# A change to a kernel

A Trainium2 kernel in Tile for eight cores. Each change is traced through the code before it is run; then its result is given, and at the end why.

## The inputs

From the reference program:

~~~python
kernel_name = 'mk_conv_preact_d1_conv_nhwc64_5c4015'
_drawn_inputs = setup_float32
def setup_float32(seed: int = 0):
    np.random.seed(seed)
    _w = jnp.asarray
    def _rec_inputs():
        import jax
        import jax.numpy as jnp
        _gk = jax.random.key(0)
        x = -0.0004039 + 1 * jax.random.normal(jax.random.fold_in(_gk, 1), (1, 512, 384, 64), jnp.float32)
        return x
    x = _rec_inputs()
    def _L0_conv_setup():
        import jax, jax.numpy as jnp
        import numpy as np
        INF = 1000000000.0
        EPS = 1e-05
        def layer_norm(x, g, b):
            mu = jnp.mean(x, axis=-1, keepdims=True)
            var = jnp.mean(jnp.square(x - mu), axis=-1, keepdims=True)
            return (x - mu) * jax.lax.rsqrt(var + EPS) * g + b
        key = jax.random.key(0)
        ks = jax.random.split(key, 12)
        B, S, N = (1, 512, 384)
        c_in, c_hid, c_z, H = (64, 32, 128, 8)
        d = c_hid * H
        sc = lambda fan: 1.0 / np.sqrt(fan)
        return {'m': jax.random.normal(ks[0], (B, S, N, c_in), jnp.float32), 'z': jax.random.normal(ks[1], (B, N, N, c_z), jnp.float32), 'mask': jnp.ones((B, N, N), jnp.float32), 'gamma_m': jnp.ones((c_in,), jnp.float32), 'beta_m': jnp.zeros((c_in,), jnp.float32), 'gamma_z': jnp.ones((c_z,), jnp.float32), 'beta_z': jnp.zeros((c_z,), jnp.float32), 'w_z': jax.random.normal(ks[2], (c_z, H), jnp.float32) * sc(c_z), 'b_z': jnp.zeros((H,), jnp.float32), 'w_v': jax.random.normal(ks[3], (c_in, d), jnp.float32) * sc(c_in), 'b_v': jnp.zeros((d,), jnp.float32), 'w_g': jax.random.normal(ks[4], (c_in, d), jnp.float32) * sc(c_in), 'b_g': jnp.zeros((d,), jnp.float32), 'w_o': jax.random.normal(ks[5], (d, c_in), jnp.float32) * sc(d), 'b_o': jnp.zeros((c_in,), jnp.float32)}
    _L0_conv_all = _L0_conv_setup()
    _L0_conv_in = {k: v for k, v in _L0_conv_all.items() if k in ('z', 'mask', 'gamma_m', 'beta_m', 'gamma_z', 'beta_z', 'w_z', 'b_z', 'w_v', 'b_v', 'w_g', 'b_g', 'w_o', 'b_o', )}
    del _L0_conv_all
    return {
        "x": x,
        "L0_conv_z": _L0_conv_in["z"],
        "L0_conv_mask": _L0_conv_in["mask"],
        "L0_conv_gamma_m": _L0_conv_in["gamma_m"],
        "L0_conv_beta_m": _L0_conv_in["beta_m"],
        "L0_conv_gamma_z": _L0_conv_in["gamma_z"],
        "L0_conv_beta_z": _L0_conv_in["beta_z"],
        "L0_conv_w_z": _L0_conv_in["w_z"],
        "L0_conv_b_z": _L0_conv_in["b_z"],
        "L0_conv_w_v": _L0_conv_in["w_v"],
        "L0_conv_b_v": _L0_conv_in["b_v"],
        "L0_conv_w_g": _L0_conv_in["w_g"],
        "L0_conv_b_g": _L0_conv_in["b_g"],
        "L0_conv_w_o": _L0_conv_in["w_o"],
        "L0_conv_b_o": _L0_conv_in["b_o"],
    }
def setup_float32(seed=0):
    import zlib
    import numpy as np
    out = dict(_drawn_inputs(seed))
    spreads = {'L0_conv_gamma_m': (1.0, 0.6),
     'L0_conv_beta_m': (0.0, 0.1),
     'L0_conv_gamma_z': (1.0, 0.6),
     'L0_conv_beta_z': (0.0, 2.0),
     'L0_conv_b_z': (0.0, 2.0),
     'L0_conv_b_v': (0.0, 0.1),
     'L0_conv_b_g': (0.0, 2.0),
     'L0_conv_b_o': (0.0, 0.1)}
    factors = {}
    for name, (base, spread) in spreads.items():
        noise = np.random.default_rng([zlib.crc32(name.encode()), seed]).standard_normal(out[name].shape)
        drawn = base * np.exp(spread * noise) if base else spread * noise
        out[name] = jnp.asarray(drawn.astype(out[name].dtype))
    for name, factor in factors.items():
        out[name] = (out[name] * factor).astype(out[name].dtype)
    return out
def setup_inputs():
    return {k: jnp.asarray(v).astype(jnp.bfloat16) for k, v in setup_float32(0).items()}
~~~

## The kernel

This version passes the check below. Parts that the changes do not touch are left out, as marked.

~~~python
from contextlib import ExitStack
import ml_dtypes
import numpy as np
from concourse import mybir
from concourse.libnrt import ArmIdentity
from concourse.replica_groups import get_dma_mask_from_physical
BF = mybir.dt.bfloat16
F32 = mybir.dt.float32
I32 = mybir.dt.int32
ET = mybir.EngineType
AF = mybir.ActivationFunctionType
OP = mybir.AluOpType
AX = mybir.AxisListType
S = 64
N = 384
NQ = 48
H = 8
CHUNKS = [4] * 10 + [2] * 12
VBUFS = 6
LOOKAHEAD = 2
RBS = {10: 2, 18: 3}
EARLY = 2
GRAM = (0, 3)
BNC = [u for u in range(8) if u not in GRAM]
NOSYNC = mybir.DependencyInfo(mybir.DependencyClass.NoSync, mybir.DependencyReason.DATA)
def input_shard_spec():
    c = ("core_a", "core_b", "hbm")
    return {
        "x": (None, c, None, None),
        "L0_conv_z": (None, c, None, None),
        "L0_conv_mask": (None, c, None),
    }
class Plan:
    LAT = 0.15
    def __init__(self, rings):
        self.ops, self.rings = [], {r: (n, []) for r, n in rings.items()}
    def op(self, prio, engs, fn, deps=(), takes=None, at=0.0):
        o = {"prio": prio, "engs": engs, "fn": fn, "deps": list(deps), "takes": takes, "users": [], "end": None, "at": at, "n": len(self.ops)}
        self.ops.append(o)
        return o
    def use(self, holder, *ops):
        holder["users"] += ops
    def run(self, tune=()):
        for n, p, e in tune:
            o = self.ops[n]
            o["prio"] = p
            if e:
                o["engs"] = {e: o["engs"][e]}
        free, todo, order = {}, list(self.ops), []
        while todo:
            cand = []
            for o in todo:
                if any(d["end"] is None for d in o["deps"]):
                    continue
                t = max([o["at"]] + [d["end"] + (0.0 if "PE" in o["engs"] and "PE" in d["engs"] else self.LAT) for d in o["deps"]])
                if o["takes"]:
                    n, held = self.rings[o["takes"]]
                    if len(held) >= n:
                        old = held[-n]
                        if any(u["end"] is None for u in old["users"]):
                            continue
                        t = max([t] + [u["end"] + self.LAT for u in old["users"]])
                e, d = min(o["engs"].items(), key=lambda ed: max(t, free.get(ed[0], 0.0)) + ed[1])
                cand.append((max(t, free.get(e, 0.0)), o, e, d))
            assert cand, "no operation can start"
            t0 = min(c[0] for c in cand)
            e0 = min((c for c in cand if c[0] <= t0 + 1e-9), key=lambda c: c[1]["prio"])[2]
            t, o, e, d = min((c for c in cand if c[2] == e0 and c[0] <= t0 + 0.1), key=lambda c: (c[1]["prio"], c[1]["n"]))
            o["end"] = free[e] = t + d
            if o["takes"]:
                self.rings[o["takes"]][1].append(o)
            todo.remove(o)
            order.append((t, len(order), o, e))
        for t, _, o, e in sorted(order, key=lambda r: r[:2]):
            o["fn"](e)
TUNE = ()
def _arm_of_logical():
    return {a.logical: a for a in (ArmIdentity(k, n=128) for k in range(128))}
def kernel(tc, ins, outs):
    nc = tc.nc
    out = outs[0]
    x = ins["x"]
    z = ins["L0_conv_z"]
    mask = ins["L0_conv_mask"]
    arms = _arm_of_logical()
    P64 = np.eye(64) - 1.0 / 64
    P128 = np.eye(128) - 1.0 / 128
    idx = np.arange(128)
    grp = ((idx[:, None] % 64) // 2 == (idx[None, :] % 64) // 2) / 32.0
    pbd = np.kron(np.eye(2), P64)
    pdup = np.concatenate([np.concatenate([P64, P64], 1)] * 2, 0)
    cf = np.concatenate([P128, grp, pbd, pdup], 1).astype(np.float32)
    hot = np.zeros((128, 2, 32))
    for par in range(2):
# ... lines 95 to 108 left out
    with ExitStack() as st:
        cp = st.enter_context(tc.sbuf_pool(name="consts", bufs=1))
# ... lines 111 to 118 left out
        def bank(name, dt=F32, w=512):
            return psM.tile([128, w], dt, tag="m1", name=name)
        def accbank(name):
            return psC.tile([128, 512], F32, tag="acc", name=name)
        def bank2(name, dt=F32, w=512):
            return psB.tile([128, 2, w], dt, tag="b2", name=name)
        def vtile(name):
            return vp.tile([128, 3072], BF, tag="v", name=name)
        def col(name):
            return ins["L0_conv_" + name][:].rearrange("(p o) -> p o", o=1)
        nc.scalar.preload_act_table_set("natural_log_exp_and_others")
        identt = cp.tile([128, 128], BF, name="ident")
        nc.gpsimd.memset(identt[:], 0.0)
        nc.gpsimd.affine_select(out=identt[:], in_=identt[:], compare_op=OP.not_equal, fill=1.0, base=0,
                                pattern=[[-1, 128]], channel_multiplier=1)
        ident = identt[:]
        XC = 8
        xa = []
        for i in range(S // XC):
            t = big.tile([96, XC * 256], BF, tag=f"xa{i}", name="xa")
            nc.sync.dma_start(out=t[:].rearrange("p (s f) -> p s f", s=XC),
                              in_=x[0, i * XC:(i + 1) * XC].rearrange("s (p j) c -> p s (j c)", j=4))
            xa.append(t[:].rearrange("p (s j c) -> p s j c", s=XC, j=4))
        vecs = cp.tile([128, 9], BF, name="vecs")
        wz = cp.tile([128, 8], BF, name="wz")
        wvg = cp.tile([64, 512], BF, name="wvg")
        wo = cp.tile([128, 2, 64], BF, name="wo")
        bo = cp.tile([128, 64], BF, name="bo")
        mk = cp.tile([128, 3, N], BF, name="mk")
        cfs = cp.tile([128, 512], F32, name="cfs")
        cbs = cp.tile([128, cb.shape[1]], BF, name="cbs")
# ... lines 150 to 164 left out
        pdupm = cfs[:, 384:512]
        hots = cbs[:, 0:64].rearrange("p (s m) -> p s m", s=2)
        onesz_s = cbs[:, 64:192].rearrange("p (s m) -> p s m", s=4)
        spreads = cbs[:, 192:704].rearrange("p (a u m) -> p a u m", a=2, u=2)
        stats_all = cp.tile([128, 8, 2], F32, name="stats_all")
        w_all = big.tile([128, 3, 8, 3, H, 16], BF, name="w_all")
        stag = [nc.dram_tensor(f"stag{i}", [8, sc, 128, 192], BF, kind="Internal") for i, sc in enumerate(CHUNKS)]
        cc = st.enter_context(tc.collective(
            replica_groups=[list(range(8))],
            shared_outs=[stats_all[:]] + [w_all[:, g_] for g_ in range(3)] + [t[:] for t in stag],
            sems=4 + len(CHUNKS)))
        zts = [vtile("zt") for _ in range(6)]
        def zload(c8):
            nc.sync.dma_start(out=zts[c8][:].rearrange("p (q f) -> p q f", q=8),
                              in_=z[0, c8 * 8:c8 * 8 + 8].rearrange("q (p j) c -> p q (j c)", j=3))
        for c8 in range(6):
            zload(c8)
        for g_ in range(3):
            for t_ in range(4):
                nc.sync.dma_start(out=mk[32 * t_:32 * t_ + 32, g_, :],
                                  in_=mask[0, 16 * g_:16 * g_ + 16, :].rearrange("(s t o) k -> t s o k", t=4, o=1)[t_].to_broadcast([4, 8, N]))
        st.enter_context(tc.manual_schedule(engines={ET.PE, ET.Activation, ET.DVE, ET.Pool, ET.SP}))
        eps = cp.tile([128, 1], F32, name="eps")
        nc.vector.memset(eps[:], 1e-5)
        vf = cp.tile([128, 9], F32, name="vf")
        gwz = cp.tile([128, 8], F32, name="gwz")
        wzp = cp.tile([128, 4, 32], BF, name="wzp")
        nc.gpsimd.memset(wzp[:], 0.0)
        wzr = cp.tile([128, 16, 8], BF, name="wzr")
        bz = cp.tile([128, 1], F32, name="bz")
        mt = cp.tile([128, 3, N], F32, name="mt")
        gwm = cp.tile([64, 512], F32, name="gwm")
        wc = cp.tile([128, 512], F32, name="wc")
        b0 = cp.tile([128, 4], F32, name="b0")
        def setup_pool(e):
            nc.gpsimd.tensor_copy(out=vf[:, 2:3], in_=vecs[:, 2:3])
            nc.gpsimd.tensor_copy(out=vf[0:64, 0:1], in_=vecs[0:64, 0:1])
            nc.gpsimd.tensor_scalar(out=gwz[:], in0=wz[:], scalar1=vf[:, 2:3], scalar2=None, op0=OP.mult)
            nc.gpsimd.tensor_scalar(out=gwm[:], in0=wvg[:], scalar1=vf[0:64, 0:1], scalar2=None, op0=OP.mult)
            nc.gpsimd.tensor_copy(out=wzr[:], in_=wz[:].rearrange("p (o h) -> p o h", o=1).to_broadcast([128, 16, 8]))
        tl = {}
        def setup_pe(e):
            ps = tl["ps"] = bank("psmall")
            nc.tensor.matmul(ps[:, 0:8], p128, gwz[:], start=True, stop=True)
            nc.tensor.matmul(ps[:, 8:9], wzr[:].rearrange("p t h -> p (t h)"), vecs[:, 3:4], start=True, stop=True)
            for b_ in range(4):
                nc.tensor.matmul(ps[:, 16 + b_:17 + b_], wvg[:, 128 * b_:128 * b_ + 128], vecs[0:64, 1:2], start=True, stop=True)
        def setup_evac(e):
            ps = tl["ps"]
            for s_ in range(4):
                nc.vector.tensor_copy(out=wzp[:, s_, 8 * s_:8 * s_ + 8], in_=ps[:, 0:8])
            nc.vector.tensor_tensor(out=bz[:], in0=ps[:, 8:9], in1=vecs[:, 8:9], op=OP.add)
            nc.vector.tensor_tensor(out=b0[:], in0=ps[:, 16:20], in1=vecs[:, 4:8], op=OP.add)
        def setup_wc(e):
            tl["pwc"] = bank("pwc")
            nc.tensor.matmul(tl["pwc"][:, :], pdupm[0:64, :], gwm[:], start=True, stop=True)
        def setup_wc2(e):
            nc.scalar.copy(out=wc[:], in_=tl["pwc"][:])
        def setup_mask(g_):
            def f(e):
                nc.gpsimd.tensor_scalar(out=mt[:, g_, :], in0=mk[:, g_, :], scalar1=-1.0, scalar2=1e9, op0=OP.add, op1=OP.mult)
            return f
        xT = big.tile([128, 32, N], BF, name="xT")
        bst = cp.tile([128, 4 * len(BNC), 6], F32, name="bst")
        warm = accbank("warm")
        gsr = cp.tile([128, 64], F32, name="gsr")
        gacc = cp.tile([128, 2], F32, name="gacc")
        gcol = cp.tile([128, 1], F32, name="gcol")
        gjunk = cp.tile([128, 128], BF, name="gjunk")
        one32 = cp.tile([96, 32], BF, name="one32")
        nc.gpsimd.memset(one32[:], 1.0)
        nc.gpsimd.memset(gacc[:], 0.0)
        nc.gpsimd.memset(gcol[:], 1.0 / (32 * 32 * N))
        def xtrans(u4):
            def f(e):
                pt = tl["xt", u4] = bank2("xt", BF, 1024)
                for uu in range(4):
                    for j in range(4):
                        for par in range(2):
                            o_ = (uu % 2) * 384 + j * 96
                            nc.tensor.transpose(pt[64 * par:64 * par + 64, uu // 2, o_:o_ + 96], xa[u4][:, 2 * uu + par, j, :], ident[0:96, 0:96])
                if u4 < 7:
                    nc.tensor.matmul(warm[:, 0:512], ident[0:96, :], xa[u4][:, 0:2, :, :].rearrange("p s j c -> p (s j c)"), start=True, stop=True)
            return f
        def xevac(u4):
            def f(e):
                pt, u0 = tl["xt", u4], u4 * 4
                nc.scalar.copy(out=xT[:, u0:u0 + 2, :].rearrange("p u (n j) -> p u j n", j=4),
                               in_=pt[:, 0, 0:768].rearrange("p (u j n) -> p u j n", u=2, j=4))
                nc.scalar.copy(out=xT[:, u0 + 2, :].rearrange("p (n j) -> p j n", j=4),
                               in_=pt[:, 1, 0:384].rearrange("p (j n) -> p j n", j=4))
                dst = xT[:, u0 + 3, :].rearrange("p (n j) -> p j n", j=4)
                src = pt[:, 1, 384:768].rearrange("p (j n) -> p j n", j=4)
                nc.scalar.copy(out=dst, in_=src)
            return f
        def xstat(u4):
            i0 = 4 * BNC.index(u4)
            def f(e):
                for uu in range(4):
                    nc.vector.bn_stats(out=bst[:, i0 + uu, :], in_=xT[:, u4 * 4 + uu, :])
            return f
        def gram(u4):
            def f(e):
                if u4 == GRAM[0]:
                    tl["gram"] = accbank("gram")
                for s_ in range(XC):
                    for jj in range(2):
                        v = xa[u4][:, s_, 2 * jj:2 * jj + 2, :].rearrange("p j c -> p (j c)")
                        nc.tensor.matmul(tl["gram"][:, 0:128], v, v, start=(u4 == GRAM[0] and s_ + jj == 0), stop=(u4 == GRAM[-1] and s_ + jj == XC))
            return f
        def gsum(u4):
            def f(e):
                if u4 == GRAM[0]:
                    tl["gsum"] = accbank("gsum")
                for t_ in range(4):
                    nc.tensor.matmul(tl["gsum"][32 * t_:32 * t_ + 32, 0:512], one32[:],
                                     xa[u4][:, 2 * t_:2 * t_ + 2, :, :].rearrange("p s j c -> p (s j c)"), start=(u4 == GRAM[0]), stop=(u4 == GRAM[-1]))
            return f
        def gred(e):
            nc.vector.tensor_reduce(out=gsr[:], in_=tl["gsum"][:, 0:512].rearrange("p (a c) -> p c a", c=64), axis=AX.X, op=OP.add)
        def gtot(e):
            tl["gt"] = bank("gt")
            nc.tensor.matmul(tl["gt"][0:64, 0:1], gsr[:], gcol[:], start=True, stop=True)
        def gdiag(e):
            nc.vector.scalar_tensor_tensor(out=gjunk[:], in0=tl["gram"][:, 0:128], scalar=1.0 / (32 * N), in1=ident,
                                           op0=OP.mult, op1=OP.mult, accum_out=gacc[:, 1:2])
        def gcopy(e):
            nc.vector.tensor_copy(out=gacc[0:64, 0:1], in_=tl["gt"][0:64, 0:1])
        mv = cp.tile([128, 2], F32, name="mv")
        mine = cp.tile([128, 2], F32, name="mine")
        def xmine(e):
            nc.vector.bn_aggr(out=mv[:], in_=bst[:].rearrange("p a b -> p (a b)"))
            nc.vector.scalar_tensor_tensor(out=mv[:, 1:2], in0=mv[:, 0:1], scalar=mv[:, 0:1], in1=mv[:, 1:2], op0=OP.mult, op1=OP.add)
            nc.vector.scalar_tensor_tensor(out=mine[:], in0=mv[:], scalar=len(BNC) / 8, in1=gacc[:], op0=OP.mult, op1=OP.add)
        def xsend(e):
            i1 = cc.remote_dma_broadcast_einops(stats_all[:], mine[:], remote_sem=cc.sems[0], repeat="R p f -> S p R f")
            cc.wait_inc(cc.sems[0], i1, acquire=[stats_all[:]])
            nc.gpsimd.dma_start(out=wo[:], in_=ins["L0_conv_w_o"][:, :].rearrange("(g p) c -> p g c", g=2))
            nc.gpsimd.dma_start(out=bo[:], in_=ins["L0_conv_b_o"][:].rearrange("(o c) -> o c", o=1).to_broadcast([128, 64]))
        ssum = cp.tile([128, 2], F32, name="ssum")
        gst = cp.tile([128, 6], F32, name="gst")
        gsd = cp.tile([128, 1], F32, name="gsd")
        w1 = cp.tile([128, 64], BF, name="w1")
        bvec = cp.tile([128, 1], F32, name="bvec")
        weff = cp.tile([128, 512], BF, name="weff")
        negm, rgn = gst[:, 2:3], gst[:, 4:5]
        x2 = []
        def x2_load():
            for i in range(S // XC):
                t = big.tile([128, XC * 192], BF, tag=f"xa{i}", name="x2")
                if i == 0:
                    nc.vector.tensor_copy(out=t[0:1, 0:1], in_=ssum[0:1, 0:1])
                nc.sync.dma_start(out=t[:].rearrange("p (s f) -> p s f", s=XC),
                                  in_=x[0, i * XC:(i + 1) * XC].rearrange("s (p j) c -> p s (j c)", j=3))
                x2.append(t[:].rearrange("p (s f) -> p s f", s=XC))
        def gn1(e):
            nc.vector.tensor_reduce(out=ssum[:], in_=stats_all[:].rearrange("p r f -> p f r"), axis=AX.X, op=OP.add)
            x2_load()
        def gn2(e):
            pg = tl["pg"] = bank("pg")
            nc.tensor.matmul(pg[:, 0:2], grpm, ssum[:], start=True, stop=True)
        def gn3(e):
            nc.vector.tensor_copy(out=gst[:, 0:2], in_=tl["pg"][:, 0:2])
            nc.vector.tensor_scalar(out=gst[:, 2:3], in0=gst[:, 0:1], scalar1=-1.0, scalar2=None, op0=OP.mult)
            nc.vector.scalar_tensor_tensor(out=gst[:, 3:4], in0=gst[:, 2:3], scalar=gst[:, 0:1], in1=gst[:, 1:2], op0=OP.mult, op1=OP.add)
        def gn4(e):
            nc.scalar.activation(out=gsd[:], in_=gst[:, 3:4], func=AF.Ln, bias=eps[:])
            nc.scalar.activation(out=gst[:, 4:5], in_=gsd[:], func=AF.Exp, scale=-0.5)
        def gn5(e):
            nc.vector.tensor_tensor(out=gst[:, 5:6], in0=gst[:, 2:3], in1=gst[:, 4:5], op=OP.mult)
            nc.vector.tensor_scalar(out=w1[:], in0=pdupm[:, 0:64], scalar1=rgn, scalar2=None, op0=OP.mult)
        def gn6(e):
            pbs = tl["pbs"] = bank("pbs")
            nc.tensor.matmul(pbs[:, 0:1], pbdm, gst[:, 5:6], start=True, stop=True)
        def gn7(e):
            nc.vector.tensor_copy(out=bvec[:], in_=tl["pbs"][:, 0:1])
        def gn8(e):
            nc.vector.tensor_scalar(out=weff[:], in0=wc[:], scalar1=rgn, scalar2=None, op0=OP.mult)
        vq = {}
        rstds = [lp.tile([128, N], BF, tag=f"rstd{mg}", bufs=1, name="rstd") for mg in range(EARLY)]
        def ln_xc(m):
            def f(e):
                xc = tl["xc", m] = bank2("xc")
                for uh in range(2):
                    for par in range(2):
                        nc.tensor.matmul(xc[64 * uh:64 * uh + 64, par, 0:N], w1[64 * par:64 * par + 64, :],
                                         xT[64 * par:64 * par + 64, 2 * m + uh, :], start=True, stop=True)
            return f
        def ln_sq(m):
            def f(e):
                sq = tl["sq", m] = lp.tile([128, 2, N], BF, name="sq", bufs=7)
                nc.scalar.activation(out=sq[:], in_=tl["xc", m][:, :, 0:N], func=AF.Square, bias=bvec[:])
            return f
        def ln_var(mg):
            def f(e):
                va = tl["va", mg] = bank("va")
                for par in range(2):
                    for mi in range(4):
                        nc.tensor.matmul(va[32 * mi:32 * mi + 32, 0:N], hots[:, par, :], tl["sq", 4 * mg + mi][:, par, :], start=(par == 0), stop=(par == 1))
            return f
        def ln_rstd(mg):
            def f(e):
                lnv = lp.tile([128, N], F32, name="lnv", bufs=1)
                nc.scalar.activation(out=lnv[:], in_=tl["va", mg][:, 0:N], func=AF.Ln, bias=eps[:])
                nc.scalar.activation(out=rstds[mg][:], in_=lnv[:], func=AF.Exp, scale=-0.5)
            return f
        def ln_bc(m):
            mg, mi = m // 4, m % 4
            hf = 64 * (mi // 2)
            bc = tl["bc", m] = bank2("bc")
            for uh in range(2):
                nc.tensor.matmul(bc[:, uh, 0:N], spreads[hf:hf + 64, mi % 2, uh, :], rstds[mg][hf:hf + 64, :], start=True, stop=True)
        def ln_mul(m):
            xs = xT[:, 2 * m:2 * m + 2, :]
            nc.vector.scalar_tensor_tensor(out=xs, in0=xs, scalar=negm, in1=tl["bc", m][:, :, 0:N], op0=OP.add, op1=OP.mult)
        newton = []
        def ln_units(mg):
            us = []
            for mi in range(4):
                us.append(lambda m=4 * mg + mi: (ln_xc(m)(0), ln_sq(m)(0)))
            d = {}
            def fin():
                ln_var(mg)(0)
                va = lp.tile([128, N], F32, tag="lnv", name="nva", bufs=1)
                nc.scalar.activation(out=va[:], in_=tl["va", mg][:, 0:N], func=AF.Identity, bias=eps[:])
                for k in ("nvc", "nyc", "ntc"):
                    d[k] = lp.tile([128, 48], F32, name=k, bufs=1)
                for mi in range(4):
                    nc.gpsimd.dma_start(out=d["nvc"][32 * mi:32 * mi + 32, :],
                                        in_=va[32 * mi:32 * mi + 4, :].rearrange("p (s f) -> p s f", s=8))
                newton.extend([lambda: None] * 5 + [steps, store])
            def steps():
                va, ya, ta = d["nvc"], d["nyc"], d["ntc"]
                rs = d["nrc"] = lp.tile([128, 48], BF, name="nrc", bufs=1)
                nc.gpsimd.tensor_scalar(out=ya[:].bitcast(I32), in0=va[:].bitcast(I32), scalar1=-0.5, scalar2=float(0x5F3759DF),
                                        op0=OP.mult, op1=OP.add)
                for it in range(2):
                    nc.gpsimd.tensor_tensor(out=ta[:], in0=ya[:], in1=ya[:], op=OP.mult)
                    nc.gpsimd.tensor_tensor(out=ta[:], in0=ta[:], in1=va[:], op=OP.mult)
                    nc.gpsimd.tensor_scalar(out=ta[:], in0=ta[:], scalar1=-0.5, scalar2=1.5, op0=OP.mult, op1=OP.add)
                    nc.gpsimd.tensor_tensor(out=ya[:] if it < 1 else rs[:], in0=ya[:], in1=ta[:], op=OP.mult)
            def store():
                rsd[mg] = tc.dram_tile([16, N], BF, name=f"rsd{mg}")
                nc.gpsimd.dma_start(out=rsd[mg][:].rearrange("r (s f) -> (r s) f", s=8), in_=d["nrc"][:])
            return us + [fin]
        def v_mm(m, half):
            if m not in vq:
                vq[m] = vtile("v")[:].rearrange("p (b i d) -> p b i d", b=2, i=6)
            pv = tl["pv", m, half] = bank2("pv")
            for a in range(2):
                i = half * 2 + a
                uh, kt = i // 3, i % 3
                for par in range(2):
                    nc.tensor.matmul(pv[:, par, a * 256:a * 256 + 256],
                                     xT[64 * par:64 * par + 64, 2 * m + uh, kt * 128:kt * 128 + 128],
                                     weff[64 * par:64 * par + 64, 0:256], start=True, stop=True)
        def v_evac(m, half, e="ACT"):
            dst = vq[m][:, :, half * 2:half * 2 + 2, :].rearrange("p b a d -> p b (a d)")
            pv = tl["pv", m, half]
            if e == "DVE":
                nc.vector.tensor_copy(out=dst, in_=pv[:])
            else:
                nc.scalar.copy(out=dst, in_=pv[:])
        rbs = {}
        rsd = {}
        def rb_store(mg):
            rsd[mg] = tc.dram_tile([128, N], BF, name=f"rsd{mg}")
            nc.sync.dma_start(out=rsd[mg][:], in_=rstds[mg][:])
        def rb_load(m):
            rb = rbs[m] = gp.tile([128, 2, N], BF, name="rb", bufs=7)
            r = (32 if m // 4 < EARLY else 4) * (m % 4)
            nc.sync.dma_start(out=rb[:].rearrange("p u n -> p (u n)"),
                              in_=rsd[m // 4][r:r + 4, :].rearrange("(a o u) n -> a o (u n)", a=2, o=1).to_broadcast([2, 64, 2 * N]))
        def shift(m):
            xs = xT[:, 2 * m:2 * m + 2, :]
            nc.gpsimd.tensor_scalar(out=xs, in0=xs, scalar1=negm, scalar2=None, op0=OP.add)
        def lnmul(m):
            xs = xT[:, 2 * m:2 * m + 2, :]
            nc.vector.tensor_tensor(out=xs, in0=xs, in1=rbs.pop(m)[:], op=OP.mult)
        def v_part(m, half):
            v_mm(m, half)
            v_evac(m, half, "ACT" if half else "DVE")
        def vunits(m):
            return [lambda: lnmul(m)] + [lambda h_=h_: v_part(m, h_) for h_ in range(3)]
        wmine = [cp.tile([128, 3, H, 16], BF, name=f"wmine{g_}") for g_ in range(3)]
# ... lines 450 to 452 left out
        zTs, sqz, accs, lgt = {}, {}, {}, {}
        def ztrans(c):
            def f(e):
                zt = zts[c // 2][:].rearrange("p (q j c) -> p q j c", q=8, j=3)
                pz = tl["pz", c] = bank2("pz", BF, 1024)
                for q_ in range(4):
                    for j in range(3):
                        o_ = (q_ % 2) * 384 + j * 128
                        nc.tensor.transpose(pz[:, q_ // 2, o_:o_ + 128], zt[:, (c % 2) * 4 + q_, j, :], ident)
            return f
        def zcopy(c):
            def f(e):
                zTs[c] = zp.tile([128, 4, N], BF, name="zT")
                dst, src = zTs[c][:].rearrange("p (a b) n -> p a (b n)", a=2), tl["pz", c][:, :, 0:768]
                if e == "DVE":
                    nc.vector.tensor_copy(out=dst, in_=src)
                else:
                    nc.scalar.copy(out=dst, in_=src)
            return f
        def zsquare(c):
            def f(e):
                sqz[c] = zp.tile([128, 4, N], BF, name="sqz", bufs=4)
                if e == "ACT":
                    nc.scalar.activation(out=sqz[c][:], in_=zTs[c][:], func=AF.Square)
                else:
                    eng = nc.vector if e == "DVE" else nc.gpsimd
                    eng.tensor_tensor(out=sqz[c][:], in0=zTs[c][:], in1=zTs[c][:], op=OP.mult)
            return f
        def zmm(which, c):
            def f(e):
                g_, c4 = c // 4, c % 4
                for w_ in which:
                    if c4 == 0:
                        accs[w_, g_] = accbank("z" + w_)
                    lhs, rhs = {"l": (wzp, zTs), "m": (onesz_s, zTs), "e": (onesz_s, sqz)}[w_]
                    for t_ in range(4):
                        nc.tensor.matmul(accs[w_, g_][32 * t_:32 * t_ + 32, 0:N], lhs[:, c4, :], rhs[c][:, t_, :], start=(c4 == 0), stop=(c4 == 3))
            return f
        softc = {}
        def soft(g_):
            d = {}
            def zs_t(k, tag=None, w=N, dt=F32):
                d[k] = zs.tile([128, w], dt, tag=tag or k, name=k)
                return d[k]
            def m2(e):
                nc.scalar.activation(out=zs_t("m2")[:], in_=accs["m", g_][:, 0:N], func=AF.Square)
            def va(e):
                nc.vector.tensor_tensor(out=zs_t("zva")[:], in0=accs["e", g_][:, 0:N], in1=d["m2"][:], op=OP.subtract)
            def ln(e):
                nc.scalar.activation(out=zs_t("sdz", "m2")[:], in_=d["zva"][:], func=AF.Ln, bias=eps[:])
            def rz(e):
                nc.scalar.activation(out=zs_t("rz", "zva")[:], in_=d["sdz"][:], func=AF.Exp, scale=-0.5)
            def plc(e):
                zs_t("lgc")
                if e == "ACT":
                    nc.scalar.copy(out=d["lgc"][:], in_=accs["l", g_][:, 0:N])
                else:
                    nc.vector.tensor_copy(out=d["lgc"][:], in_=accs["l", g_][:, 0:N])
            def lg(e):
                nc.vector.tensor_tensor(out=zs_t("lg")[:], in0=d["lgc"][:], in1=d["rz"][:], op=OP.mult)
            def lg2(e):
                nc.vector.scalar_tensor_tensor(out=zs_t("lg2")[:], in0=d["lg"][:], scalar=bz[:], in1=mt[:, g_, :].rearrange("p (n j) -> p j n", j=3),
                                               op0=OP.add, op1=OP.add)
            def nmx(e):
                nc.vector.tensor_reduce(out=zs_t("nmx", w=1)[:], in_=d["lg2"][:], axis=AX.X, op=OP.max, negate=True)
            def ex(e):
                zs_t("ex", dt=BF)
                zs_t("sm", w=1)
                nc.scalar.activation(out=d["ex"][:].rearrange("p (n j) -> p j n", j=3), in_=d["lg2"][:].rearrange("p (j n) -> p j n", j=3), func=AF.Exp, bias=d["nmx"][:], accum_out=d["sm"][:])
            def wn(e):
                nc.vector.reciprocal(out=zs_t("rs", w=1)[:], in_=d["sm"][:])
                nc.vector.tensor_scalar(out=zs_t("dg", w=128, dt=BF)[:], in0=ident, scalar1=d["rs"][:], scalar2=None, op0=OP.mult)
            def pw(e):
                d["pw"] = bank("pw")
                for kt in range(3):
                    nc.tensor.matmul(d["pw"][:, kt * 128:kt * 128 + 128], d["ex"][:, kt * 128:kt * 128 + 128], d["dg"][:], start=True, stop=True)
            def wm(e):
                for kt in range(3):
                    nc.vector.tensor_copy(
                        out=wmine[g_][:, kt].rearrange("p h (s t) -> p t s h", t=4),
                        in_=d["pw"][:, kt * 128:kt * 128 + 128].rearrange("p (t s h) -> p t s h", t=4, s=4))
            def bcast(e):
                n_ = cc.remote_dma_broadcast_einops(
                    w_all[:, g_].rearrange("p r a b c -> p r (a b c)"), wmine[g_][:].rearrange("p a b c -> p (a b c)"),
                    remote_sem=cc.sems[1 + g_], repeat="R p f -> S p R f")
                cc.wait_inc(cc.sems[1 + g_], n_, acquire=[w_all[:, g_]])
            softc[g_] = plc
            return [("ACT", .37, m2), ("DVE", .47, va), ("ACT", .51, ln), ("ACT", .41, rz), ("DVE", .47, lg), ("DVE", .40, lg2),
                    ("DVE", .47, nmx), ("ACT", .60, ex), ("DVE", .30, wn), ("PE", .28, pw), ("DVE", .60, wm), ("POOL", .40, bcast)]
        gts = {}
        def gate_mm(pr, hg):
            if pr not in gts:
                gts[pr] = gp.tile([128, 2, 2, N], BF, name="g", bufs=3)
            pgt = tl["pgt", pr, hg] = bank2("pgt")
            for par in range(2):
                nc.tensor.matmul(pgt[:, par, 0:N], weff[64 * par:64 * par + 64, 256 + 128 * hg:384 + 128 * hg],
                                 xT[64 * par:64 * par + 64, pr, :], start=True, stop=True)
        def gate_act(pr, hg):
            nc.scalar.activation(out=gts[pr][:, hg], in_=tl["pgt", pr, hg][:, :, 0:N], func=AF.Sigmoid, bias=b0[:, 2 + hg:3 + hg])
        plan = Plan({"b2": 2, "m1": 1, "acc": 3, "zT": 4, "sqz": 4, "sq": 7})
        P, U = plan.op, plan.use
        spool = P(1, {"POOL": 1.5}, setup_pool, at=13.0)
        xs_, xe_, xtr_ = [], [], []
        for u4 in range(8):
            t_ = P(0, {"PE": 1.6}, xtrans(u4), at=3.4 + 1.2 * u4, takes="b2")
            xtr_.append(t_)
            e_ = P(0, {"ACT": 1.45}, xevac(u4), [t_])
            U(t_, e_)
            xe_.append(e_)
            if u4 in BNC:
                xs_.append(P(0, {"DVE": 0.47 * 4}, xstat(u4), [e_]))
        g_ = []
        for u4 in GRAM:
            g_.append(P(0.05, {"PE": 1.1}, gram(u4), g_[-2:-1], at=3.6 + 1.2 * u4))
            g_.append(P(0.05, {"PE": 0.3}, gsum(u4), g_[-2:-1], at=3.6 + 1.2 * u4))
        gd_ = P(0.1, {"DVE": 0.28}, gdiag, g_[-2:-1])
        gr_ = P(0.1, {"DVE": 0.65}, gred, g_[-1:])
        gt_ = P(0.1, {"PE": 0.1}, gtot, [gr_], takes="m1")
        gc_ = P(0.1, {"DVE": 0.1}, gcopy, [gt_])
        U(gt_, gc_)
        xm = P(0, {"DVE": 0.5}, xmine, xs_ + [gd_, gc_])
        xsnd = P(0, {"POOL": 2.0}, xsend, [xm])
        spe = P(1, {"PE": 0.3}, setup_pe, [spool], takes="m1", at=14.0)
        sev = P(1, {"DVE": 0.5}, setup_evac, [spe])
        U(spe, sev)
        smask = [P(0.9, {"POOL": 0.4}, setup_mask(g_), at=26.0) for g_ in range(3)]
        a_ = P(0.95, {"PE": 1.2}, setup_wc, [sev], takes="m1", at=15.0)
        swc = P(0.95, {"ACT": 0.48}, setup_wc2, [a_, xe_[7]])
        U(a_, swc)
        E_, zl_, zt_all = {}, {}, []
        for c in range(12):
            t_ = P(1, {"PE": 0.9}, ztrans(c), [xe_[min(7, 4 + c)]] ,
                   takes="b2", at=[17, 19.4, 21.8, 24.2, 26.6, 29.0][c // 2])
            zt_all.append(t_)
            c_ = P(1, {"DVE": 0.87, "ACT": 1.35}, zcopy(c), [t_], takes="zT")
            U(t_, c_)
            q_ = P(1.1, {"ACT": 1.39, "DVE": 0.88, "POOL": 3.06}, zsquare(c), [c_], takes="sqz")
            g_ = c // 4
            pre = [E_[4 * g_ - 1], softs[g_ - 1]["plc"], softs[g_ - 1]["m2"]] if c % 4 == 0 and c else [xtr_[-1], gd_]
            epre = [softs[g_ - 1]["va"]] if c % 4 == 0 and c else [gr_]
            if c % 4:
                pre = [l_]
            l_ = P(1.2, {"PE": 0.55}, zmm("lm", c), [c_, sev] + pre)
            E_[c] = P(1.3, {"PE": 0.3}, zmm("e", c), [q_, l_] + ([E_[c - 1]] if c % 4 else epre))
            U(c_, q_, l_)
            U(q_, E_[c])
            if c == 0:
                softs = {}
            if c % 4 == 3:
                steps = soft(g_)
                pc_ = P(0.4, {"DVE": 0.47, "ACT": 0.42}, softc[g_], [l_])
                prev, named = [l_], {"plc": pc_}
                for k_, (eng, dur, fn) in enumerate(steps):
                    extra = {1: [E_[c]], 4: [pc_], 5: [smask[g_]]}.get(k_, [])
                    o_ = P(0.5, {eng: dur}, fn, prev + extra, takes="m1" if eng == "PE" else None)
                    if eng == "DVE" and k_ == 10:
                        U(pw_, o_)
                    if eng == "PE":
                        pw_ = o_
                    named[fn.__name__] = o_
                    prev = [o_]
                softs[g_] = named
        g1 = P(0.6, {"DVE": 0.17}, gn1, [xsnd], at=30.5)
        g2 = P(0.6, {"PE": 0.1}, gn2, [g1], takes="m1")
        g3 = P(0.6, {"DVE": 0.6}, gn3, [g2])
        U(g2, g3)
        g4 = P(0.6, {"ACT": 0.5}, gn4, [g3])
        g5 = P(0.6, {"DVE": 0.3}, gn5, [g4])
        g6 = P(0.6, {"PE": 0.1}, gn6, [g5], takes="m1")
        g7 = P(0.6, {"DVE": 0.1}, gn7, [g6])
        U(g6, g7)
        g8 = P(0.7, {"DVE": 0.4}, gn8, [g4, swc])
        rs_ = []
        for mg in range(EARLY):
            sq_ = []
            for mi in range(4):
                m = 4 * mg + mi
                x_ = P(2 + mg, {"PE": 0.35}, ln_xc(m), [g5], takes="b2")
                q_ = P(2 + mg, {"ACT": 0.79}, ln_sq(m), [x_, g7], takes="sq")
                U(x_, q_)
                sq_.append(q_)
                if m >= LOOKAHEAD:
                    P(4, {"POOL": 2.2}, lambda e, m=m: shift(m), [x_])
            v_ = P(2 + mg, {"PE": 0.6}, ln_var(mg), sq_, takes="m1")
            for q_ in sq_:
                U(q_, v_)
            r_ = P(2 + mg, {"ACT": 0.88}, ln_rstd(mg), [v_])
            U(v_, r_)
            rs_.append(r_)
        nets = [P(0, {"NET": 2.6}, lambda e: None, [softs[g_]["bcast"]]) for g_ in range(3)]
        netw = nets[2]
        tab = P(4.6, {"ACT": 1.28}, lambda e: nc.scalar.preload_act_table_set("sigmoid_and_others"), rs_ + [softs[g_]["ex"] for g_ in range(3)])
        evs = []
        for m in range(LOOKAHEAD):
            b_ = P(4.5 + m / 8, {"PE": 0.5}, lambda e, m=m: ln_bc(m), [rs_[m // 4]], takes="b2")
            x_ = P(4.5 + m / 8, {"DVE": 0.93}, lambda e, m=m: ln_mul(m), [b_])
            U(b_, x_)
            for h_ in range(3):
                a_ = P(4.5 + m / 8, {"PE": 0.4}, lambda e, m=m, h_=h_: v_mm(m, h_), [x_, g8, zt_all[2 * m + 1]], takes="b2")
                c_ = P(4.5 + m / 8, {"ACT": 0.91, "DVE": 1.1}, lambda e, m=m, h_=h_: v_evac(m, h_, e), [a_])
                U(a_, c_)
                evs.append(c_)
            if m == 0:
                gt_ = []
                for hg in range(2):
                    a_ = P(4.6, {"PE": 0.3}, lambda e, hg=hg: gate_mm(0, hg), [x_, g8], takes="b2")
                    gt_.append(P(4.6, {"ACT": 0.8}, lambda e, hg=hg: gate_act(0, hg), [a_, tab]))
                    U(a_, gt_[-1])
        first = P(0, {"PE": 0.01}, lambda e: None, [netw] + evs[:3] + gt_[:1])
        plan.run(TUNE)
        zst.close()
        ps0.close()
        psA = st.enter_context(tc.psum_pool(name="psA", bufs=4))
        def bank(name):
            return psA.tile([128, 512], F32, tag="a1", name=name)
        ap = st.enter_context(tc.sbuf_pool(name="ap", bufs=2))
        def send(ch, ost):
            sc = CHUNKS[ch]
            s0 = sum(CHUNKS[:ch])
            for arm in tc.SwitchCoreId([ET.Pool, ET.SP], n=128):
                r = arm.logical % 8
                root = arms[arm.logical - r]
                if r != 0:
                    cc.remote_dma(stag[ch][r].rearrange("s p f -> p s f"), ost[:],
                                  remote_sem=cc.sems[4 + ch], pid=root.pa.pnc, routing_id=root.pa.rid,
                                  dma_engine_mask=get_dma_mask_from_physical(arm.pa.phys, root.pa.phys))
                else:
                    cc.wait_entry_barrier(synchronizes=[stag[ch][:]])
                    n = sum(get_dma_mask_from_physical(arms[arm.logical + k].pa.phys, arm.pa.phys).bit_count() for k in range(1, 8))
# ... lines 682 to 686 left out
        ogs = {}
        state = {"ch": 0, "left": CHUNKS[0], "ost": None}
        pending = []
        def gate(pr, hg):
            if pr < 32:
                gate_mm(pr, hg)
                gate_act(pr, hg)
        def attend(pr, par, hg):
            m, uh = pr // 2, pr % 2
            if par == 0 and hg == 0:
                ogs[pr] = ap.tile([128, 2, 2, N], BF, name="og")
            pa = bank("pa")
            for kt in range(3):
                for hl in range(4):
                    h = hg * 4 + hl
                    nc.tensor.matmul(pa[32 * hl:32 * hl + 32, 0:N].rearrange("p (r g q) -> p r g q", r=8, g=3),
                                     vq[m][:, par, uh * 3 + kt, 32 * h:32 * h + 32],
                                     w_all[:, :, :, kt, h, :].rearrange("p g r q -> p r g q"), start=(kt == 0), stop=(kt == 2))
# ... lines 705 to 707 left out
        def residual(pr):
            if pr >= 32:
                return
            s0 = 2 * pr
            x2b = x2bs[pr] = ap.tile([128, 2, 192], BF, name="x2b", bufs=7)
            nc.gpsimd.tensor_tensor(out=x2b[:].rearrange("p s (j c) -> p (s j) c", c=64),
                                    in0=x2[s0 // XC][:, s0 % XC:s0 % XC + 2, :].rearrange("p s (j c) -> p (s j) c", c=64),
                                    in1=bo[:].rearrange("p (o c) -> p o c", o=1).to_broadcast([128, 6, 64]), op=OP.add)
        def project(pr):
            ch, left = state["ch"], state["left"]
            if left == CHUNKS[ch]:
                state["ost"] = ap.tile([128, CHUNKS[ch], 192], BF, name="ost", bufs=6)
# ... lines 720 to 724 left out
            for par in range(2):
                for j in range(3):
                    for hg in range(2):
                        nc.tensor.matmul(po[:, par * 192 + j * 64:par * 192 + j * 64 + 64],
                                         og[:, hg, par, :].rearrange("p (n j) -> p j n", j=3)[:, j, :],
                                         wo[:, hg, :], start=(hg == 0), stop=(hg == 1))
# ... lines 731 to 735 left out
            if state["left"] == 0:
                pending.append((ch, ost))
                state["ch"] = ch + 1
                state["left"] = CHUNKS[ch + 1] if ch + 1 < len(CHUNKS) else 0
        extra, lus = [], []
        for mg in range(EARLY):
# ... lines 742 to 775 left out
~~~

## The check

Each version is built for the chip and then run in the instruction-level simulator with its race detector on. The run must end, and the outputs must be finite and agree with the reference within bounds. A version can fail by a data race, a semaphore race, a deadlock, NaN or inf, wrong values, a read of memory that it has not written, or a refusal by the build. The simulator fills memory that was never written with NaN and refuses most reads of bytes that still belong to an earlier tile. Tile gives a tile its slot at its first write; tiles of one tag take their slots in the order in which the code first writes them, while other ready work may be reordered; a deadlock over slots is found when the kernel is built.

## Change 1, to the kernel above

~~~diff
--- before.py
+++ after.py
@@ -21,6 +21,7 @@
 RBS = {10: 2, 18: 3}
 EARLY = 2
 GRAM = (0, 3)
+ZFREE = 3
 BNC = [u for u in range(8) if u not in GRAM]
 NOSYNC = mybir.DependencyInfo(mybir.DependencyClass.NoSync, mybir.DependencyReason.DATA)
 def input_shard_spec():
@@ -73,7 +74,37 @@
             order.append((t, len(order), o, e))
         for t, _, o, e in sorted(order, key=lambda r: r[:2]):
             o["fn"](e)
-TUNE = ()
+TUNE = (
+    (0, 73.82, None), (1, 74.73, None), (2, 71.96, None), (3, 77.49, None), (4, 80.2, None), (5, 65.86, None), (6, 70.71, None), (7, 70.32, None),
+    (8, 71.84, None), (9, 68.28, None), (10, 71.55, None), (11, 72.79, None), (12, 68.58, None), (13, 65.67, None), (14, 75.52, None),
+    (15, 65, None), (16, 44.92, None), (17, 42.55, None), (18, 43.84, None), (19, 78.08, None), (20, 60.89, None), (21, 76.9, None),
+    (22, 70.17, None), (23, 78.4, None), (24, 38.08, None), (25, 46.81, None), (26, 45.08, None), (27, 59.67, None), (28, 47.09, None),
+    (29, 63.66, None), (30, 72.3, None), (31, 63.44, None), (32, 61.35, None), (33, 61.34, None), (34, 58.37, None), (35, 77.39, None),
+    (36, 63.65, None), (37, 39.42, None), (38, 70.01, None), (39, 72.01, None), (40, 77.73, None), (41, 80.22, None), (42, 69.87, None),
+    (43, 45.3, None), (44, 77.17, None), (45, 73.85, None), (46, 45.61, 'ACT'), (47, 35.84, None), (48, 71.54, None), (49, 63.27, None),
+    (50, 62.38, 'ACT'), (51, 76.85, 'DVE'), (52, 69.88, None), (53, 70.15, None), (54, 47.1, None), (55, 35.04, 'ACT'), (56, 44.93, 'ACT'),
+    (57, 73.28, None), (58, 61.28, None), (59, 43.86, None), (60, 61.73, None), (61, 36.77, None), (62, 74.35, None), (63, 47.86, None),
+    (64, 74.31, None), (65, 76.64, None), (66, 37.39, None), (67, 74, None), (68, 68.34, None), (69, 59.01, None), (70, 47.11, None),
+    (71, 43.82, None), (72, 70.12, None), (73, 80.25, None), (74, 63.66, None), (75, 74.96, None), (76, 66.35, None), (77, 66.12, None),
+    (78, 43.74, 'DVE'), (79, 38.25, 'DVE'), (80, 74.36, None), (81, 37.36, None), (82, 71.87, None), (83, 75.85, None), (84, 75.85, None),
+    (85, 72.92, None), (86, 75.21, None), (87, 69.12, None), (88, 38.35, None), (89, 37.56, 'POOL'), (90, 61.53, None), (91, 45.7, None),
+    (92, 65.86, None), (93, 46.85, None), (94, 69.13, 'ACT'), (95, 72.66, None), (96, 43.91, None), (97, 60.87, 'DVE'), (98, 60.49, None),
+    (99, 71.95, None), (100, 41.15, None), (101, 45.88, None), (102, 71.82, None), (103, 37.35, None), (104, 72.99, None), (105, 68.88, None),
+    (106, 68.74, None), (107, 41.49, None), (108, 70.02, None), (109, 70.96, None), (110, 59.46, None), (111, 63.68, 'DVE'), (112, 64.46, 'POOL'),
+    (113, 71.8, None), (114, 35.52, None), (115, 60.36, None), (116, 74.33, None), (117, 75.42, 'ACT'), (118, 74.92, None), (119, 78.24, None),
+    (120, 46.83, None), (121, 62.44, 'DVE'), (122, 49.09, None), (123, 70.42, None), (124, 44.04, None), (125, 61.04, None), (126, 69.92, None),
+    (127, 46.2, 'POOL'), (128, 74.24, None), (129, 76.66, None), (130, 36.81, 'DVE'), (131, 65.19, None), (132, 43.85, None), (133, 43.27, None),
+    (134, 59.62, None), (135, 49.12, None), (136, 74.75, None), (137, 60.88, None), (138, 59.4, None), (139, 48.67, None), (140, 69.01, None),
+    (141, 63.33, None), (142, 45.84, None), (143, 71.39, None), (144, 64.55, None), (145, 74.33, None), (146, 47.08, None), (147, 66.66, None),
+    (148, 47.86, None), (149, 76.98, None), (150, 45.32, None), (151, 39.47, None), (152, 76.78, None), (153, 66.67, None), (154, 67.18, None),
+    (155, 70.01, None), (156, 74.28, None), (157, 74.89, None), (158, 65.2, None), (159, 72.5, None), (160, 44.22, None), (161, 71.59, None),
+    (162, 35.91, None), (163, 45.69, None), (164, 61.54, None), (165, 76.87, None), (166, 61.35, None), (167, 76.79, None), (168, 72.36, None),
+    (169, 70.1, None), (170, 76.73, None), (171, 71.4, None), (172, 45.04, None), (173, 70.24, None), (174, 64.37, None), (175, 48.36, None),
+    (176, 74.98, None), (177, 69.04, None), (178, 35.89, None), (179, 60.58, None), (180, 64.56, None), (181, 43.89, None), (182, 71.94, None),
+    (183, 49.44, None), (184, 67.67, None), (185, 71.37, None), (186, 47.17, None), (187, 47.3, None), (188, 72.56, None), (189, 74.72, None),
+    (190, 66.69, None), (191, 80.22, None), (192, 77.29, None), (193, 76.67, None), (194, 44.4, None), (195, 76.81, None), (196, 73.52, None),
+    (197, 79.63, None), (198, 77.63, 'DVE'), (199, 76.33, None), (200, 43.93, 'DVE'), (201, 48.32, None),
+)
 def _arm_of_logical():
     return {a.logical: a for a in (ArmIdentity(k, n=128) for k in range(128))}
 def kernel(tc, ins, outs):
@@ -177,7 +208,7 @@
         def zload(c8):
             nc.sync.dma_start(out=zts[c8][:].rearrange("p (q f) -> p q f", q=8),
                               in_=z[0, c8 * 8:c8 * 8 + 8].rearrange("q (p j) c -> p q (j c)", j=3))
-        for c8 in range(6):
+        for c8 in range(ZFREE):
             zload(c8)
         for g_ in range(3):
             for t_ in range(4):
@@ -240,9 +271,8 @@
                 pt = tl["xt", u4] = bank2("xt", BF, 1024)
                 for uu in range(4):
                     for j in range(4):
-                        for par in range(2):
-                            o_ = (uu % 2) * 384 + j * 96
-                            nc.tensor.transpose(pt[64 * par:64 * par + 64, uu // 2, o_:o_ + 96], xa[u4][:, 2 * uu + par, j, :], ident[0:96, 0:96])
+                        o_ = (uu % 2) * 384 + j * 96
+                        nc.tensor.matmul(pt[:, uu // 2, o_:o_ + 96], xa[u4][:, 2 * uu:2 * uu + 2, j, :], ident[0:96, 0:96], is_transpose=True)
                 if u4 < 7:
                     nc.tensor.matmul(warm[:, 0:512], ident[0:96, :], xa[u4][:, 0:2, :, :].rearrange("p s j c -> p (s j c)"), start=True, stop=True)
             return f
@@ -299,6 +329,9 @@
         def xsend(e):
             i1 = cc.remote_dma_broadcast_einops(stats_all[:], mine[:], remote_sem=cc.sems[0], repeat="R p f -> S p R f")
             cc.wait_inc(cc.sems[0], i1, acquire=[stats_all[:]])
+            nc.gpsimd.tensor_copy(out=zts[ZFREE][0:1, 0:1], in_=mine[0:1, 0:1])
+            for c8 in range(ZFREE, 6):
+                zload(c8)
             nc.gpsimd.dma_start(out=wo[:], in_=ins["L0_conv_w_o"][:, :].rearrange("(g p) c -> p g c", g=2))
             nc.gpsimd.dma_start(out=bo[:], in_=ins["L0_conv_b_o"][:].rearrange("(o c) -> o c", o=1).to_broadcast([128, 64]))
         ssum = cp.tile([128, 2], F32, name="ssum")
@@ -554,7 +587,7 @@
         spool = P(1, {"POOL": 1.5}, setup_pool, at=13.0)
         xs_, xe_, xtr_ = [], [], []
         for u4 in range(8):
-            t_ = P(0, {"PE": 1.6}, xtrans(u4), at=3.4 + 1.2 * u4, takes="b2")
+            t_ = P(0, {"PE": 0.95}, xtrans(u4), at=3.4 + 1.2 * u4, takes="b2")
             xtr_.append(t_)
             e_ = P(0, {"ACT": 1.45}, xevac(u4), [t_])
             U(t_, e_)
@@ -571,7 +604,11 @@
         gc_ = P(0.1, {"DVE": 0.1}, gcopy, [gt_])
         U(gt_, gc_)
         xm = P(0, {"DVE": 0.5}, xmine, xs_ + [gd_, gc_])
-        xsnd = P(0, {"POOL": 2.0}, xsend, [xm])
+        xsnd = P(0, {"POOL": 0.5}, xsend, [xm])
+        snet = P(0, {"NET": 2.4}, lambda e: None, [xsnd])
+        zq_ = [None] * ZFREE
+        for c8 in range(ZFREE, 6):
+            zq_.append(P(0, {"ZQ": 2.35 if zq_[-1] else 3.1}, lambda e: None, [zq_[-1] or xsnd]))
         spe = P(1, {"PE": 0.3}, setup_pe, [spool], takes="m1", at=14.0)
         sev = P(1, {"DVE": 0.5}, setup_evac, [spe])
         U(spe, sev)
@@ -581,8 +618,8 @@
         U(a_, swc)
         E_, zl_, zt_all = {}, {}, []
         for c in range(12):
-            t_ = P(1, {"PE": 0.9}, ztrans(c), [xe_[min(7, 4 + c)]] ,
-                   takes="b2", at=[17, 19.4, 21.8, 24.2, 26.6, 29.0][c // 2])
+            t_ = P(1, {"PE": 0.9}, ztrans(c), [xe_[min(7, 4 + c)]] + ([zq_[c // 2]] if zq_[c // 2] else []),
+                   takes="b2", at=17 + 2.4 * (c // 2))
             zt_all.append(t_)
             c_ = P(1, {"DVE": 0.87, "ACT": 1.35}, zcopy(c), [t_], takes="zT")
             U(t_, c_)
@@ -612,7 +649,7 @@
                     named[fn.__name__] = o_
                     prev = [o_]
                 softs[g_] = named
-        g1 = P(0.6, {"DVE": 0.17}, gn1, [xsnd], at=30.5)
+        g1 = P(0.6, {"DVE": 0.17}, gn1, [snet])
         g2 = P(0.6, {"PE": 0.1}, gn2, [g1], takes="m1")
         g3 = P(0.6, {"DVE": 0.6}, gn3, [g2])
         U(g2, g3)
@@ -658,7 +695,7 @@
                     a_ = P(4.6, {"PE": 0.3}, lambda e, hg=hg: gate_mm(0, hg), [x_, g8], takes="b2")
                     gt_.append(P(4.6, {"ACT": 0.8}, lambda e, hg=hg: gate_act(0, hg), [a_, tab]))
                     U(a_, gt_[-1])
-        first = P(0, {"PE": 0.01}, lambda e: None, [netw] + evs[:3] + gt_[:1])
+        first = P(0, {"PE": 0.01}, lambda e: None, nets + evs[:3] + gt_[:1])
         plan.run(TUNE)
         zst.close()
         ps0.close()
~~~

### Trace

1. The hunks, in order.
   - `ZFREE = 3` is a new constant.
   - `TUNE` goes from empty to 202 entries (operation number, priority, optional engine), read by `Plan.run`.
   - The opening loop loads `zts[0..2]` only (tag `v`).
   - `xtrans` replaces two 64-column transposes by one 128-column `matmul(..., is_transpose=True)` into `pt` (tag `b2`).
   - `xsend` adds a Pool copy into `zts[3]` and the SP loads of `zts[3..5]`.
   - Plan entries: shorter `xtrans` and `xsend`, new `snet` and `zq_`, `ztrans` waits for `zq_`, `gn1` waits for `snet` without `at=30.5`, and `first` takes all `nets`.

2. Do the `TUNE` numbers match the operations? `spool` is 0. The eight `xtrans` groups take 1 to 22, the gram group 23 to 30, `xm` 31, `xsnd` 32, `snet` 33, `zq_` 34 to 36, and `spe` to `swc` 37 to 43. Chunk 0 is 44 to 48. Group 0's softmax is 64 to 76, group 1's 97 to 109, group 2's 130 to 142. `g1` to `g8` are 143 to 150, the norm 151 to 176, `nets` 177 to 179, `tab` 180, `first` 201. The count ends at 201, as the table does. Forced engines, for example: 46 is `zsquare(0)`, which has ACT; 89 is `zsquare(6)`, which has POOL; 97 is a `plc` with DVE; 198 and 200 are `v_evac` with DVE. No KeyError arises from `o["engs"][e]`.

3. The merged transpose. `xa[u4][:, 2*uu:2*uu+2, j, :]` is [96, 2, 64], so 128 stationary columns over K = 96, and `ident[0:96, 0:96]` is moving. The Trainium skill gives a PE transpose as `out = in.T @ identity`, with the data as the stationary side. Column 64*par + c lands on partition 64*par + c, exactly where the removed `pt[64 * par:64 * par + 64, ...]` put it. For uu = 3, j = 3: `o_` = 384 + 288 = 672, ending at 768, bank 1; 1536 bytes is inside 2 KiB. The output is bf16 like the input; 96 is even and the start word-aligned, so the paired 2-byte words land in place. `start` is omitted, but a 2-byte transpose never accumulates. The two-dimensional stationary pattern is one start address and steps, which operands allow.

4. `zts[3..5]`: who writes them before `ztrans(6)`? `zload(c8)` fills 8 × 384 = 3072 elements, the whole tile. `ztrans(c)` for c ≥ 6 depends on `zq_[c // 2]`, chained from `xsnd`, so `xsend` is emitted first and the read follows the DMA write. The Pool copy of `mine[0:1, 0:1]` is overwritten by the load, a tracked write after write. `mine` is written by `xmine`, a dependency of `xsnd`.

5. Could the wait in `xsend` now lock the queues? The broadcast is issued before `cc.wait_inc`, so every core sends before any waits. Even if that wait holds Pool, the copy and the SP loads only come later, and no peer's send depends on them. The x2 loads sit behind the z loads on SP, being issued from `gn1`, which follows `snet`.

6. Slots of tag `v`: six. First writes run `zts[0..2]`, then `zts[3..5]` in `xsend`, then `vq[0]`, `vq[1]` in `v_evac`. `v_evac` follows `g8`, `g1` and `xsnd`, so the order holds. `vq[0]` takes `zts[0]`'s slot, while `v_mm` names only `zt_all[1]`. Can `ztrans(0)` (priority 77.17) trail `ztrans(1)` (63.27)? Yes: at 17 number 1 goes first. Number 0 follows at about 17.9, when the last x evacuation has freed its slot, since chunks 2 and 3 have `at=19.4`. The v work is far later, after the statistics network and the norm. Not reached.

7. The reordering of `xtrans`, run by hand. `xtrans(0)` 3.4 to 4.35; `gsum(0)` (38.08) 4.35; `xtrans(1)` 4.65; `gram(0)` 5.6; `xtrans(2)` 6.7; `gsum(3)`, `gram(3)` from 7.65; `xtrans(3)` 9.05; `xtrans(4)` 10. Then a freed slot goes to `xtrans(6)` (42.55), next to `xtrans(7)` (60.89), last to `xtrans(5)` (75.52) near 14.65.

8. That matters for `warm`, tag `acc`: the first `zmm` waits for `xtr_[-1]`, number 7, while number 5 still writes `warm`. If `zmm("lm", 0)` and `zmm("e", 0)` were emitted earlier, the slot would be asked back too soon. They need `ztrans(0)` and `zcopy(0)`, at 17 or later, so number 5 at about 14.65 precedes them.

9. `gsum` is now first written before `gram`, so the acc order is `warm`, `gsum`, `gram`. `m` of group 0 may then take `gsum`'s slot, and `zmm("lm", 0)` names `gd_` but not `gr_`. `gr_` is ready near 8.1 on DVE, with priority 47.09, well before 17. The order closes it.

10. x2 over the `xa` slots: `gn1` lost `at=30.5`. Its chain holds `xstat` of groups 1, 2, 4 to 7 and both gram pairs, but not `xtrans(0)` or `xtrans(3)`. These stand at 3.4 and 9.05, before `xm`, so all `xa` readers precede the x2 writes.

11. The seven `sq` slots for eight uses: can the plan jam? `ln_xc` priorities give m = 7, 4, 5, 3, 1, 2, 6, 0. The eighth, m = 0, needs m = 7's slot, so `ln_var(1)`; its inputs 4, 5, 6, 7 are all among the first seven. It runs. The order 0 before 6 would have jammed, but 70.1 is below 71.59.

12. Other rings: `m1`, `b2`, `zT`, `sqz` claims are guarded by recorded users, and the emission follows planned start times. The `zs` pool's depth is in left-out lines; softmax groups start several microseconds apart, which leaves no printed overlap fault. Broadcasts use `cc.sems[1 + g_]`, one per group, so group order is free. `tab` waits for every `ex` and both `rs_`, so no Ln or Exp follows the table switch.

13. Weighing: no certain fault was found. The riskiest new access is `ztrans(6)` reading the late-loaded `zts[3]`, closed by `[zq_[c // 2]]` after `xsnd`. The remaining doubt is a slot cycle among the reordered operations, most of all in the unseen `zs` depth. The forecast is that the version should pass.

Verdict before the run: it passes the check (chance of passing: 80 in 100).

### Result

The version was refused by the build.

~~~text
AssertionError: matmul: the stationary operand (lhsT) lowers to [[2048, 96], [256, 2], [1, 64]], which must be a [K, M] pattern with exactly one free dimension (got 3 dims including the partition dim); slice or rearrange lhsT so its free dims merge (the compiler back end: "RHS AP can only have one free dimension")
~~~

## Trying a fix

The message says that a matmul's stationary operand lowers to `[[2048, 96], [256, 2], [1, 64]]`, where one free dimension is required. It is `xa[u4][:, 2 * uu:2 * uu + 2, j, :]` in `xtrans`: 96 partitions of 8 × 256 = 2048 elements, two `s` rows 4 × 64 = 256 apart, then 64 channels one apart. The rows would merge only at a step of 64, so the merged `is_transpose=True` line set off the refusal. Step 3 allowed several steps there. The data must be the stationary side, so a repair has to supply one free run per instruction. Making each `s` pair adjacent in `xa` would cut the x loads' runs from 512 to 128 bytes. Restoring the two 64-column transposes leaves the layout alone. The other printed stationary operands have one free dimension: `gram`'s `j` and `c` merge, and `og`'s has step 3.

~~~diff
--- before.py
+++ after.py
@@ -272,6 +272,7 @@
                 for uu in range(4):
                     for j in range(4):
-                        o_ = (uu % 2) * 384 + j * 96
-                        nc.tensor.matmul(pt[:, uu // 2, o_:o_ + 96], xa[u4][:, 2 * uu:2 * uu + 2, j, :], ident[0:96, 0:96], is_transpose=True)
+                        for par in range(2):
+                            o_ = (uu % 2) * 384 + j * 96
+                            nc.tensor.transpose(pt[64 * par:64 * par + 64, uu // 2, o_:o_ + 96], xa[u4][:, 2 * uu + par, j, :], ident[0:96, 0:96])
                 if u4 < 7:
                     nc.tensor.matmul(warm[:, 0:512], ident[0:96, :], xa[u4][:, 0:2, :, :].rearrange("p s j c -> p (s j c)"), start=True, stop=True)
~~~

Each transpose again takes 64 contiguous channels, one free dimension, and writes the same partitions and columns as the version that passed. The plan's 0.95 for `xtrans` stays, so the order that `TUNE` yields does not move; it is an estimate and guards nothing. No tile or slot is added. The risk is a second fault hidden by the refusal: a slot cycle in the reordered plan, the late z loads, or the `zs` depth in left-out lines. That risk is moderate. Chance of passing: 82 in 100.

The patched version passed the check.

The pass confirms that the stationary operand caused the refusal, and it met no second fault in the reordered plan, the late z loads or the slots; the patched version was not run on a chip. The patch cures the fault. It gives up only the merging, so the 16 merged transposes per `xtrans` become 32 again, and keeps `TUNE`, `ZFREE` and the new dependencies. The planned 0.95, chosen for the merged form, could be estimated anew.

## Why change 1 failed

The rule that decides the case comes from the message: the stationary operand of a matmul is a [K, M] pattern with exactly one free dimension. Two free dimensions that each hold several elements, as here, count as one only where the outer step equals the inner count times the inner step.

Before the change, the `par` loop kept these lines inside the rule. `xa[u4][:, 2 * uu + par, j, :]` fixes both s and j, so only c is left as a free dimension, and the two halves met in `pt` through the output's partitions.

On a chip. The build refuses this version, so no program exists and nothing reaches a chip.

The trace in hindsight. Step 3 went wrong. It wrote down the shape [96, 2, 64] and closed with "The two-dimensional stationary pattern is one start address and steps, which operands allow". That carried the general description of an operand over to the stationary operand, without asking whether a matmul restricts it further, and never computed the steps.

The printed code gave a warning. `gram` also passes a two-index stationary slice, but takes adjacent j values and merges them with `.rearrange("p j c -> p (j c)")`; the `wzr` operand in `setup_pe` is flattened likewise. The same flattening over s is not available, because the other j values lie between.

The bank arithmetic of step 3 holds, and the patched version uses the same columns; its column mapping of the merged form was not run. Step 6 erred without consequence: `ztrans(1)` waits for `xe_[5]`, and `xtrans(5)`, started near 14.65, is evacuated only after 17, so number 0 goes first.

Step 11 misread the table. The `ln_xc` of m = 0 is operation 151 with priority 39.47, the lowest of the eight; 71.59 belongs to operation 161, `ln_var(0)`. The `sq` slots are also taken by `ln_sq`, not by `ln_xc`.

The conclusions of steps 2 and 11, that no KeyError arises and the plan does not jam, stand: `Plan.run` places every operation before it calls any `fn`, and the refusal came from an `fn`. The refused build did not test the ordering and access of steps 4 to 12. The patched version leaves the plan's entries and order as they were and passes, so the check found no fault there.

To carry over. When a change widens the stationary operand of a matmul without `perf_mode=DoubleRow` over a second index, compute the element step of each free dim; unless the outer step equals the inner count times the inner step, the free dims do not merge into one and the build refuses the operand.
